# Convolutional softmax attention, causal linear attention and top-2 mixture of experts

A Trainium2 kernel in raw Bass, and a series of changes to it. Each change is traced through the code, then its result is given.

The five engine programs run side by side, and semaphores order them. A loop of `B + 2` = 10 steps pipelines eight images: each step runs convolutional attention on image `step`, linear attention on image `step - 1` and routing on image `step - 2`. Pool scatters every token's row, with its weight and destination, into `rows_x` by expert, and the vector engine builds `table`, which gives each block its first row and its expert. Then 39 blocks of 128 rows pass in 13 turns of three slots through load, transpose, the expert matmuls, SiLU, weighting and a scatter to `rows_y`. At the end the two rows of each token are loaded and added to `t2`.

## The inputs

The reference program's inputs, by name, type and shape:

~~~text
x: float32 [8, 128, 16, 16]
L0_conv_wq: float32 [64, 128]
L0_conv_bq: float32 [64]
L0_conv_wk: float32 [64, 128]
L0_conv_bk: float32 [64]
L0_conv_wv: float32 [128, 128]
L0_conv_wkm: float32 [1, 128]
L0_conv_bkm: float32 [1]
L0_conv_gamma: float32 [1]
L1_attn_q_w: float32 [128, 128]
L1_attn_q_b: float32 [128]
L1_attn_k_w: float32 [128, 128]
L1_attn_k_b: float32 [128]
L1_attn_v_w: float32 [128, 128]
L1_attn_v_b: float32 [128]
L1_attn_out_w: float32 [128, 128]
L1_attn_out_b: float32 [128]
L1_ffn_router_w: float32 [128, 8]
L1_ffn_w1: float32 [8, 128, 256]
L1_ffn_w2: float32 [8, 256, 128]
L1_ffn_w3: float32 [8, 128, 256]
~~~

## The kernel

This version passes the check below. Parts that the changes do not touch are left out, as marked.

~~~python
from contextlib import ExitStack
import numpy as np
import concourse.bass as bass
from concourse import mybir
ALU = mybir.AluOpType
ACT = mybir.ActivationFunctionType
AX = mybir.AxisListType
F32 = mybir.dt.float32
BF16 = mybir.dt.bfloat16
I32 = mybir.dt.int32
U32 = mybir.dt.uint32
P = 128
B = 8
N = 256
T = N // P
NT = B * T
TOKENS = B * N
PROJ = 64
H = 8
D = P // H
E = 8
F = 256
FK = F // P
TOP_K = 2
LN_EPS = 1e-5
DEN_EPS = 1e-6
CAP = TOKENS + P
DUMMY = E * CAP
BLOCKS = TOP_K * TOKENS // P + E - 1
ROW = P + 2
W_COL, DEST_COL = P, P + 1
SKIP = 1 << 20
UNROLL = 3
TURNS = BLOCKS // UNROLL
assert BLOCKS % UNROLL == 0
PARTS = 4
C_ID = 0
C_COS = C_ID + P
C_EXPERT = C_COS + B * H
C_ECAP = C_EXPERT + E
C_HALF = C_ECAP + E
C_BLOCK = C_HALF + T
C_END = C_BLOCK + BLOCKS
V_QB, V_KB, V_CQB, V_CKB, V_GAMMA, V_END = range(6)
T_ROW, T_EXPERT, T_PAD = 0, BLOCKS, 2 * BLOCKS
T_END = T_PAD + E
def constants():
    f = np.zeros((P, C_END), np.float32)
    f[:, C_ID:C_ID + P] = np.eye(P)
    for gap in range(B):
        for h in range(H):
            f[h * D:(h + 1) * D, C_COS + gap * H + h] = np.cos(np.pi / 2 * gap / B)
    f[:, C_EXPERT:C_EXPERT + E] = np.arange(E)
    f[:, C_ECAP:C_ECAP + E] = np.arange(E) * CAP
    f[:, C_HALF:C_HALF + T] = -0.5
    f[:, C_BLOCK:C_BLOCK + BLOCKS] = np.arange(BLOCKS)
    before = np.triu(np.ones((P, P), np.float32), 1)
    both = np.concatenate([before, np.ones((P, P), np.float32)], axis=1)
    dest = (np.arange(TOP_K)[None, None, :] * TOKENS + np.arange(P)[:, None, None] * NT
            + np.arange(NT)[None, :, None])
    return f, both, dest.reshape(P, NT * TOP_K).astype(np.float32)
def hybrid_block(nc, x_ch, x_tok, w_conv, w_lin, w_router, w13, w2, vecs, bias_rows, cst_f, cst_tri, cst_dest,
                 out):
    ctx = ExitStack()
    with ctx:
        def sb(name, shape, dt=F32):
            return ctx.enter_context(nc.sbuf_tensor(name, shape, dt))
        def sem(name):
            return ctx.enter_context(nc.semaphore(name))
        rows_x = nc.dram_tensor("rows_x", [E * CAP + P, ROW], F32, kind="Internal").ap()
        rows_y = nc.dram_tensor("rows_y", [TOP_K * TOKENS, P], F32, kind="Internal").ap()
        X = sb("X", [P, B, N])
        XT = sb("XT", [P, B, T, P])
        WC = sb("WC", [P, 2 * (PROJ + 1) + P])
        WL = sb("WL", [P, 4 * P])
        WR = sb("WR", [P, E])
        W13 = sb("W13", [P, E * 2 * F])
        W2 = sb("W2", [P, E * FK * P])
        VEC = sb("VEC", [P, V_END])
        BR = sb("BR", [65, 2 * P])
        CF = sb("CF", [P, C_END])
        TRI32 = sb("TRI32", [P, 2 * P])
        TRI = sb("TRI", [P, 2 * P], BF16)
        DEST = sb("DEST", [P, NT * TOP_K])
        wq, wk, wv = WC[:, 0:PROJ + 1], WC[:, PROJ + 1:2 * PROJ + 2], WC[:, 2 * PROJ + 2:]
        lq, lk, lv, lo = (WL[:, n * P:(n + 1) * P] for n in range(4))
        ident = CF[:, C_ID:C_ID + P]
        b_part = [sb(f"b_part{n}", [65, 2 * P], BF16) for n in range(3)]
        b_rest = [sb(f"b_rest{n}", [65, 2 * P]) for n in range(2)]
        BIAS = sb("BIAS", [65, 2 * P], BF16)
        ONES = sb("ONES", [65, P], BF16)
        vb_row, ob_row = BIAS[:, 0:P], BIAS[:, P:2 * P]
        cqb8 = sb("cqb8", [PROJ + 1, 1])
        cq = sb("cq", [PROJ + 1, 2, N])
        ck = sb("ck", [PROJ + 1, 2, N])
        cv = sb("cv", [P, 2, T, P])
        nmax = sb("nmax", [P, 2, T])
        rsum = sb("rsum", [P, 2, T])
        rinv = sb("rinv", [P, T])
        gsc = sb("gsc", [P, T])
        prob = sb("prob", [P, T, N])
        probT = sb("probT", [P, T, N])
        t1 = sb("t1", [P, 2, T, P])
        st1 = sb("st1", [P, T, 6])
        mv1 = sb("mv1", [P, T, 2])
        ve1 = sb("ve1", [P, T])
        rs1 = sb("rs1", [P, T])
# ... lines 108 to 118 left out
        attT = sb("attT", [P, N])
        t2 = sb("t2", [P, NT, P])
        st2 = sb("st2", [P, T, 6])
        mv2 = sb("mv2", [P, T, 2])
        ve2 = sb("ve2", [P, T])
        rs2 = sb("rs2", [P, T])
        xrow = sb("xrow", [P, NT, TOP_K, ROW])
        x2T = sb("x2T", [P, N])
        top = sb("top", [P, T, 8])
# ... lines 128 to 131 left out
        wfirst = sb("wfirst", [P, T])
        chosen = sb("chosen", [P, T, TOP_K])
        mask = sb("mask", [P, T * TOP_K, E])
        hits = sb("hits", [P, T, E], BF16)
        seen = sb("seen", [P, NT + 1, E], BF16)
        base = sb("base", [P, T, E])
        where = sb("where", [P, T * TOP_K, E])
        slot = sb("slot", [P, NT * TOP_K], I32)
        cnt = sb("cnt", [1, E])
        up = sb("up", [1, E], I32)
        nbi = sb("nbi", [1, E], I32)
        nblk = sb("nblk", [1, E])
        one8 = sb("one8", [1, E])
# ... lines 145 to 151 left out
        row_f = sb("row_f", [1, BLOCKS])
        table = sb("table", [1, T_END], I32)
        pad = sb("pad", [P, ROW])
        xb = sb("xb", [P, UNROLL, ROW])
# ... lines 156 to 159 left out
        hidT = sb("hidT", [P, UNROLL, FK, P])
        yb = sb("yb", [P, UNROLL, P])
        goes = sb("goes", [P, UNROLL], I32)
        y1 = sb("y1", [P, NT, P])
        y2 = sb("y2", [P, NT, P])
        ps = ctx.enter_context(nc.psum_tensor("ps", [P, 8, 512], F32))
        bank = lambda n: ps[:, n, :]
# ... lines 167 to 233 left out
        gap_done = sem("gap_done")
        eg_done = sem("eg_done")
        w_done = sem("w_done")
        hits_done = sem("hits_done")
        rank_done = sem("rank_done")
        slot_done = sem("slot_done")
        scattered = sem("scattered")
        cnt_done = sem("cnt_done")
        table_done = sem("table_done")
        pads_stored = sem("pads_stored")
        dve = sem("dve")
        xb_loaded = [sem(f"xb_loaded{n}") for n in range(UNROLL)]
        xbT_done = sem("xbT_done")
        xbT_read = sem("xbT_read")
        gu_done = sem("gu_done")
        gate_done = sem("gate_done")
        hid_done = sem("hid_done")
        hT_done = sem("hT_done")
        hT_read = sem("hT_read")
        yb_done_pe = sem("yb_done_pe")
        yb_done = sem("yb_done")
        goes_done = sem("goes_done")
        taken = sem("taken")
        store_turns = sem("store_turns")
        yb_stored = [sem(f"yb_stored{n}") for n in range(UNROLL)]
        y_loaded = [sem(f"y_loaded{n}") for n in range(4)]
        sum_done = sem("sum_done")
        out_stored = sem("out_stored")
        block = ctx.enter_context(nc.Block())
        rows_y_v = rows_y.rearrange("(c p t) d -> c p t d", c=TOP_K, p=P)
        @block.sync
        def _(sp):
            sp.dma_start(X[:, 0, :], x_ch[:, 0, :]).then_inc(ld_x[0], 16)
            sp.dma_start(WC[:, :], w_conv).then_inc(ld_conv, 16)
            sp.dma_start(VEC[:, :], vecs).then_inc(ld_vec, 16)
            sp.dma_start(CF[:, :], cst_f).then_inc(ld_cst, 16)
            sp.dma_start(XT[:, 0, :, :], x_tok[:, 0, :, :]).then_inc(ld_x[0], 16)
            sp.dma_start(BR[:, :], bias_rows).then_inc(ld_bias, 16)
            sp.dma_start(WL[:, :], w_lin).then_inc(ld_lin, 16)
            sp.dma_start(WR[:, :], w_router).then_inc(ld_lin, 16)
            sp.dma_start(TRI32[:, :], cst_tri).then_inc(ld_tri, 16)
            sp.dma_start(DEST[:, :], cst_dest).then_inc(ld_dest, 16)
            for i in range(1, B):
                sp.dma_start(X[:, i, :], x_ch[:, i, :]).then_inc(ld_x[i], 16)
                sp.dma_start(XT[:, i, :, :], x_tok[:, i, :, :]).then_inc(ld_x[i], 16)
            sp.dma_start(W13[:, :], w13).then_inc(ld_w13, 16)
            sp.dma_start(W2[:, :], w2).then_inc(ld_w13, 16)
# ... lines 281 to 286 left out
            sp.wait_ge(pads_stored, 16 * (E + 1))
            sp.wait_ge(scattered, 16 * NT * TOP_K)
            def load(s, n, used=None):
                row = sp.value_load(table[0:1, bass.ds(s, 1)], min_val=0, max_val=DUMMY)
                if used is not None:
                    sp.wait_ge(xbT_done, used)
                    sp.wait_ge(taken, used)
                sp.dma_start(xb[:, n, :], rows_x[bass.ds(row, P), :]).then_inc(xb_loaded[n], 16)
            for n in range(UNROLL):
                load(n, n)
            with sp.Fori(1, TURNS) as turn:
                for n in range(UNROLL):
                    s = turn * UNROLL + n
                    load(s, n, s - UNROLL + 1)
            for n in range(UNROLL):
                sp.wait_ge(yb_stored[n], 16 * TURNS)
            for q in range(PARTS):
                a, b = q * NT // PARTS, (q + 1) * NT // PARTS
                sp.dma_start(y1[:, a:b, :], rows_y_v[0, :, a:b, :]).then_inc(y_loaded[q], 16)
                sp.dma_start(y2[:, a:b, :], rows_y_v[1, :, a:b, :]).then_inc(y_loaded[q], 16)
            for q in range(PARTS):
                a, b = q * NT // PARTS, (q + 1) * NT // PARTS
                sp.wait_ge(sum_done, q + 1)
                sp.dma_start(out[:, a:b, :], y2[:, a:b, :]).then_inc(out_stored, 16)
            sp.wait_ge(out_stored, 16 * PARTS)
        @block.gpsimd
        def _(pool):
            pool.memset(pad[:, 0:DEST_COL], 0.0).then_inc(pad_ready, 1)
            pool.memset(pad[:, DEST_COL:ROW], float(SKIP)).then_inc(pad_ready, 1)
            pool.wait_ge(ld_dest, 16)
            pool.tensor_copy(xrow[:, :, :, DEST_COL].rearrange("p t c -> p (t c)"),
                             DEST[:, :]).then_inc(dest_ready, 1)
            def rstd_lin(i):
                pool.wait_ge(ve1_done, i + 1)
                if i >= 1:
                    pool.wait_ge(xn_done, 2 * i)
                pool.tensor_tensor(rs1[:, :], ve1[:, :], CF[:, C_HALF:C_HALF + T], ALU.pow).then_inc(rs1_done, 1)
            def rstd_ffn(i):
                pool.wait_ge(ve2_done, i + 1)
                if i >= 1:
                    pool.wait_ge(xrow_done, 2 * i)
                pool.tensor_tensor(rs2[:, :], ve2[:, :], CF[:, C_HALF:C_HALF + T], ALU.pow).then_inc(rs2_done, 1)
            def products(i):
                pool.wait_ge(lqk_read, 2 * (i + 1))
                if i >= 1:
                    pool.wait_ge(sc_done, i)
                pool.tensor_tensor(qk[:, 0:i + 1, :], kT[:, 0:i + 1, :],
                                   qT[:, :].unsqueeze(1).broadcast_to([P, i + 1, N]), ALU.mult).then_inc(qk_done, 1)
            def scatter(i):
                pool.wait_ge(slot_done, i + 1)
                pool.wait_ge(w_done, 2 * (i + 1))
                pool.wait_ge(xrow_done, 2 * (i + 1))
                pool.wait_ge(dest_ready, 1)
                for t in range(T * i, T * i + T):
                    for c in range(TOP_K):
                        g = t * TOP_K + c
                        pool.indirect_dma_start(rows_x, bass.IndirectOffsetOnAxis(ap=slot[:, g:g + 1], axis=0),
                                                xrow[:, t, c, :], None, bounds_check=DUMMY + P - 1,
                                                oob_is_err=False).then_inc(scattered, 16)
            for step in range(B + 2):
                i, j, k = step, step - 1, step - 2
                if 0 <= j < B:
                    products(j)
                if 0 <= k < B:
                    scatter(k)
                if i < B:
                    rstd_lin(i)
                if 0 <= j < B:
                    rstd_ffn(j)
            last_row = pool.to_reg(TOP_K * TOKENS - 1)
            def store(n, count):
                pool.wait_ge(goes_done, count)
                pool.wait_ge(yb_done, count)
                pool.sem_inc(store_turns, 1)
                pool.indirect_dma_start(
                    rows_y, bass.IndirectOffsetOnAxis(ap=goes[:, n:n + 1], axis=0),
                    yb[:, n, :], None, bounds_check=last_row,
                    oob_is_err=False).then_inc(yb_stored[n], 16)
            with pool.Fori(0, TURNS) as turn:
                for n in range(UNROLL):
                    store(n, turn * UNROLL + n + 1)
        @block.scalar
        def _(act):
            act.wait_ge(ld_vec, 16)
            act.mul(cqb8[:, :], VEC[0:PROJ + 1, V_CQB:V_CQB + 1], PROJ ** -0.5).then_inc(cqb_ready, 1)
            def conv_qk(i):
                b = i % 2
                act.wait_ge(cqk_done, i + 1)
                if i == 0:
                    act.wait_ge(cqb_ready, 1)
                if i >= 2:
                    act.wait_ge(sim_done, i - 1)
                    act.wait_ge(co_done, i - 1)
                act.activation(cq[:, b, :], ps_cqk[0:PROJ + 1, 0, :], ACT.Identity, bias=cqb8[:, :],
                               scale=PROJ ** -0.5).then_inc(cqk_read, 1)
                act.activation(ck[:, b, :], ps_cqk[0:PROJ + 1, 1, :], ACT.Identity,
                               bias=VEC[0:PROJ + 1, V_CKB:V_CKB + 1]).then_inc(cqk_read, 1)
                act.wait_ge(cv_done, i + 1)
                act.activation(cv[:, b, :, :], ps_cv, ACT.Copy).then_inc(cv_read, 1)
            def conv_exp(i):
                b = i % 2
                act.wait_ge(max_done, i + 1)
                if i >= 1:
                    act.wait_ge(pT_done, i)
                for t in range(T):
                    act.activation(prob[:, t, :], ps_sim[:, t, :], ACT.Exp, bias=nmax[:, b, t:t + 1],
                                   accum_out=rsum[:, b, t:t + 1]).then_inc(exp_done, 1)
            def conv_pT(i):
                act.wait_ge(pT_done, i + 1)
                if i >= 1:
                    act.wait_ge(co_done, i)
                act.activation(probT[:, :, :], ps_pT, ACT.Copy).then_inc(pT_read, 1)
            def lin_xT(i):
                act.wait_ge(xT_done, i + 1)
                if i >= 1:
                    act.wait_ge(lv_done, i)
                act.activation(xnT[:, :], ps_xT, ACT.Copy).then_inc(xT_read, 1)
            def lin_qkv(i):
                act.wait_ge(lqk_done, i + 1)
                if i >= 1:
                    act.wait_ge(qk_done, i)
                act.activation(qT[:, :], ps_qk[:, 0, :], ACT.Relu, bias=VEC[:, V_QB:V_QB + 1]).then_inc(lqk_read, 1)
                act.activation(kT[:, i, :], ps_qk[:, 1, :], ACT.Relu, bias=VEC[:, V_KB:V_KB + 1]).then_inc(lqk_read, 1)
                act.wait_ge(lv_done, i + 1)
                act.activation(vt[:, i, :].rearrange("p (t c) -> p t c", t=T), ps_v, ACT.Copy).then_inc(lv_read, 1)
            def lin_aT(i):
                act.wait_ge(aT_done, i + 1)
                if i >= 1:
                    act.wait_ge(y_done, i)
                act.activation(attT[:, :], ps_aT, ACT.Copy).then_inc(aT_read, 1)
            def route_xT(i):
                act.wait_ge(x2T_done, i + 1)
                if i >= 1:
                    act.wait_ge(log_done, i)
                act.activation(x2T[:, :], ps_x2T, ACT.Copy).then_inc(x2T_read, 1)
            def route_exp(i):
                act.wait_ge(gap_done, i + 1)
                if i >= 1:
                    act.wait_ge(w_done, 2 * i)
                act.activation(eg[:, :], gap[:, :], ACT.Exp).then_inc(eg_done, 1)
            for step in range(B + 2):
                i, j, k = step, step - 1, step - 2
                if i < B:
                    conv_qk(i)
                if 0 <= j < B:
                    lin_xT(j)
                if i < B:
                    conv_exp(i)
                if 0 <= j < B:
                    lin_qkv(j)
                if 0 <= k < B:
                    route_xT(k)
                if i < B:
                    conv_pT(i)
                if 0 <= k < B:
                    route_exp(k)
                if 0 <= j < B:
                    lin_aT(j)
            def turn_x(s, n, count):
                act.wait_ge(xbT_done, count)
                act.activation(xbT[:, n, :], ps_xbT, ACT.Copy).then_inc(xbT_read, 1)
            def silu(s, n, count):
                act.wait_ge(gu_done, count)
                act.activation(gate[:, n, :], ps_gu[n][:, 0:F], ACT.Silu).then_inc(gate_done, 1)
            turn_x(0, 0, 1)
            turn_x(1, 1, 2)
            silu(0, 0, 1)
            turn_x(2, 2, 3)
            silu(1, 1, 2)
            def step_of(s, n, base):
                m = (n + 2) % UNROLL
                act.wait_ge(gu_done, base + n)
                turn_x(s + 2, m, base + n + 3)
                act.wait_ge(hid_done, base + n - 1)
                silu(s + 1, (n + 1) % UNROLL, base + n + 2)
            for n in (1, 2):
                act.wait_ge(gu_done, n)
                turn_x(n + 2, (n + 2) % UNROLL, n + 3)
                if n >= 2:
                    act.wait_ge(hid_done, n - 1)
                silu(n + 1, (n + 1) % UNROLL, n + 2)
            with act.Fori(1, TURNS - 1) as turn:
                for n in range(UNROLL):
                    step_of(turn * UNROLL + n, n, turn * UNROLL)
            last = (TURNS - 1) * UNROLL
            step_of(last, 0, last)
# ... lines 473 to 475 left out
        def _(pe):
# ... lines 477 to 489 left out
            def conv_scores(i):
                b = i % 2
                pe.wait_ge(cqk_read, 2 * (i + 1))
                if i >= 1:
                    pe.wait_ge(exp_done, 2 * i)
                for t in range(T):
                    last = pe.matmul(ps_sim[:, t, :], cq[:, b, t * P:(t + 1) * P], ck[:, b, :], start=True, stop=True)
                last.then_inc(sim_done, 1)
            def conv_turn(i):
                if i == 0:
                    pe.wait_ge(ld_cst, 16)
                pe.wait_ge(exp_done, 2 * (i + 1))
                for k in range(T):
                    for t in range(T):
                        last = pe.transpose(ps_pT[:, k, t * P:(t + 1) * P], prob[:, t, k * P:(k + 1) * P], ident)
                last.then_inc(pT_done, 1)
            def conv_out(i):
                b = i % 2
                pe.wait_ge(pT_read, i + 1)
                pe.wait_ge(cv_read, i + 1)
                for t in range(T):
                    for k in range(T):
                        last = pe.matmul(ps_co[:, t, :], probT[:, k, t * P:(t + 1) * P], cv[:, b, k, :],
                                         start=(k == 0), stop=(k == T - 1))
                last.then_inc(co_done, 1)
            def lin_turn(i):
                pe.wait_ge(xn_done, 2 * (i + 1))
                if i >= 1:
                    pe.wait_ge(aT_read, i)
                for t in range(T):
                    last = pe.transpose(ps_xT[:, t * P:(t + 1) * P], xn[:, t, :], ident)
                last.then_inc(xT_done, 1)
# ... lines 522 to 536 left out
            def lin_scores(i):
                pe.wait_ge(qk_done, i + 1)
                if i >= 1:
                    pe.wait_ge(sco_done, i)
                for j in range(i + 1):
                    heads = CF[:, C_COS + (i - j) * H:C_COS + (i - j + 1) * H]
                    for t in range(T):
                        last = pe.matmul(ps_sc[:, j, t * H:(t + 1) * H], qk[:, j, t * P:(t + 1) * P], heads,
                                         start=True, stop=True)
                last.then_inc(sc_done, 1)
            def lin_out_turn(i):
                pe.wait_ge(att_done, i + 1)
                for t in range(T):
                    last = pe.transpose(ps_aT[:, t * P:(t + 1) * P], num[:, 0, t * P:(t + 1) * P], ident)
                last.then_inc(aT_done, 1)
            def lin_out(i):
                pe.wait_ge(aT_read, i + 1)
                pe.wait_ge(lv_read, i + 1)
                for t in range(T):
                    pe.matmul(ps_y[:, t, :], attT[:, t * P:(t + 1) * P], lo, start=True, stop=False)
                    last = pe.matmul(ps_y[:, t, :], ONES[:, :], ob_row, start=False, stop=True)
                last.then_inc(y_done, 1)
            def route_turn(i):
                pe.wait_ge(xrow_done, 2 * (i + 1))
                if i >= 1:
                    pe.wait_ge(slot_done, i)
                for t in range(T):
                    last = pe.transpose(ps_x2T[:, t * P:(t + 1) * P], xrow[:, i * T + t, 0, 0:P], ident)
                last.then_inc(x2T_done, 1)
            def route_logits(i):
                pe.wait_ge(x2T_read, i + 1)
                for t in range(T):
                    last = pe.matmul(ps_log[:, t, :], x2T[:, t * P:(t + 1) * P], WR[:, :], start=True, stop=True)
                last.then_inc(log_done, 1)
            def route_rank(i):
                pe.wait_ge(hits_done, 3 * (i + 1))
                pe.wait_ge(tri_ready, 1)
                for t in range(T):
                    pe.matmul(ps_rank[:, t, :], TRI[:, 0:P], hits[:, t, :], start=True, stop=False)
                    last = pe.matmul(ps_rank[:, t, :], TRI[:, P:2 * P], seen[:, i * T + t, :], start=False, stop=True)
                last.then_inc(rank_done, 1)
            for step in range(B + 2):
                i, j, k = step, step - 1, step - 2
                if i < B:
                    conv_proj(i)
# ... lines 582 to 588 left out
                    route_turn(k)
                    route_logits(k)
                if i < B:
                    conv_turn(i)
                if 0 <= j < B:
                    lin_scores(j)
                if 0 <= k < B:
                    route_rank(k)
                if i < B:
                    conv_out(i)
                if 0 <= j < B:
                    lin_out_turn(j)
                    lin_out(j)
            pe.wait_ge(slot_done, B)
            pe.matmul(ps_cnt, TRI[:, P:P + 1], seen[:, NT, :], start=True, stop=True).then_inc(cnt_done, 1)
            def turn_x(s, n, count, before):
                if before is not None:
                    pe.wait_ge(xbT_read, before)
                pe.wait_ge(xb_loaded[n], count)
                pe.transpose(ps_xbT, xb[:, n, 0:P], ident).then_inc(xbT_done, 1)
            def expert(s):
                return pe.value_load(table[0:1, bass.ds(T_EXPERT + s, 1)], min_val=0, max_val=E - 1)
            def gate_up(s, n, count, before):
                e = expert(s)
                if before is not None:
                    pe.wait_ge(hid_done, before)
                pe.wait_ge(xbT_read, count)
                pe.matmul(ps_gu[n], xbT[:, n, :], W13[:, bass.ds(e * (2 * F), 2 * F)], start=True, stop=True)\
                  .then_inc(gu_done, 1)
            def turn_h(s, n, count, before):
                if before is not None:
                    pe.wait_ge(hT_read, before)
                pe.wait_ge(hid_done, count)
                for k in range(FK):
                    last = pe.transpose(ps_hT[:, k, :], hid[:, n, k * P:(k + 1) * P], ident)
                last.then_inc(hT_done, 1)
            def down(s, n, count, before):
                e = expert(s)
                if before is not None:
                    pe.wait_ge(yb_done, before)
                pe.wait_ge(hT_read, count)
                for k in range(FK):
                    last = pe.matmul(ps_yb, hidT[:, n, k, :], W2[:, bass.ds(e * (FK * P) + k * P, P)],
                                     start=(k == 0), stop=(k == FK - 1))
                last.then_inc(yb_done_pe, 1)
            pe.wait_ge(ld_w13, 32)
            pe.wait_ge(table_done, 1)
            turn_x(0, 0, 16, None)
            turn_x(1, 1, 16, 1)
            gate_up(0, 0, 1, None)
            def step_of(s, n, turn, first=False, last=False):
                if not (last and n >= 1):
                    turn_x(s + 2, (n + 2) % UNROLL, (turn + (1 if n == 0 else 2)) * 16, s + 2)
                if not (last and n == 2):
                    gate_up(s + 1, (n + 1) % UNROLL, s + 2, None if first and n < 2 else s - 1)
                turn_h(s, n, s + 1, None if first and n == 0 else s)
                if not (first and n == 0):
                    down(s - 1, (n + 2) % UNROLL, s, None if first and n == 1 else s - 1)
            for n in range(UNROLL):
                step_of(n, n, 0, first=True)
            with pe.Fori(1, TURNS - 1) as turn:
                for n in range(UNROLL):
                    step_of(turn * UNROLL + n, n, turn)
            for n in range(UNROLL):
                step_of((TURNS - 1) * UNROLL + n, n, TURNS - 1, last=True)
            down(BLOCKS - 1, UNROLL - 1, BLOCKS, BLOCKS - 1)
        @block.vector
        def _(dv):
            links = [0]
            def link(ins):
                links[0] += 1
                ins.then_inc(dve, 1)
                dv.wait_ge(dve, links[0])
# ... lines 662 to 680 left out
            def conv_max(i):
                dv.wait_ge(sim_done, i + 1)
                if i >= 2:
                    dv.wait_ge(exp_done, 2 * (i - 1))
                dv.tensor_reduce(nmax[:, i % 2, :], ps_sim, AX.X, ALU.max, negate=True).then_inc(max_done, 1)
            def conv_add(i):
                b = i % 2
                dv.wait_ge(exp_done, 2 * (i + 1))
                link(dv.reciprocal(rinv[:, :], rsum[:, b, :]))
                link(dv.tensor_scalar(gsc[:, :], rinv[:, :], VEC[:, V_GAMMA:V_GAMMA + 1], None, ALU.mult))
                dv.wait_ge(co_done, i + 1)
                dv.wait_ge(ld_x[i], 32)
# ... lines 693 to 702 left out
            def norm_stats(x, st, mv, ve, done):
                for t in range(T):
                    last = dv.bn_stats(st[:, t, :], x[:, t, :])
                link(last)
                for t in range(T):
                    last = dv.bn_aggr(mv[:, t, :], st[:, t, :])
                link(last)
                dv.tensor_scalar(ve[:, :], mv[:, :, 1], LN_EPS, None, ALU.add).then_inc(done, 1)
            def lin_norm(i):
                dv.wait_ge(rs1_done, i + 1)
                if i >= 1:
                    dv.wait_ge(xT_done, i)
                for t in range(T):
                    dv.tensor_scalar(xn[:, t, :], t1[:, i % 2, t, :], mv1[:, t, 0:1], rs1[:, t:t + 1],
                                     ALU.subtract, ALU.mult).then_inc(xn_done, 1)
            def lin_weights(i):
                dv.wait_ge(sc_done, i + 1)
                sc = ps_sc[:, 0:i + 1, :]
                link(dv.tensor_reduce(den[:, :], sc.rearrange("p j g -> p g j"), AX.X, ALU.add))
                link(dv.tensor_scalar(denm[:, :], den[:, :], DEN_EPS, None, ALU.max))
                link(dv.reciprocal(dinv[:, :], denm[:, :]))
                dv.tensor_tensor(sco[:, 0:i + 1, :], sc, dinv[:, :].unsqueeze(1).broadcast_to([P, i + 1, T * H]),
                                 ALU.mult).then_inc(sco_done, 1)
# ... lines 726 to 740 left out
            def lin_add(i):
                dv.wait_ge(y_done, i + 1)
                x = t2[:, i * T:(i + 1) * T, :]
                dv.tensor_tensor(x, ps_y, t1[:, i % 2, :, :], ALU.add).then_inc(t2_done, 1)
                dv.wait_ge(t2_done, i + 1)
                if i >= 1:
                    dv.wait_ge(rs2_done, i)
                norm_stats(x, st2, mv2, ve2, ve2_done)
            def route_norm(i):
                dv.wait_ge(rs2_done, i + 1)
                for t in range(T):
                    dv.tensor_scalar(xrow[:, i * T + t, :, 0:P],
                                     t2[:, i * T + t, :].unsqueeze(1).broadcast_to([P, TOP_K, P]),
                                     mv2[:, t, 0:1], rs2[:, t:t + 1], ALU.subtract, ALU.mult).then_inc(xrow_done, 1)
            def route_top(i):
# ... lines 756 to 764 left out
                link(last)
                link(dv.tensor_copy(chosen[:, :, :], topi[:, :, 0:TOP_K]))
                g = T * TOP_K
                link(dv.tensor_tensor(mask[:, :, :],
                                      CF[:, C_EXPERT:C_EXPERT + E].unsqueeze(1).broadcast_to([P, g, E]),
                                      chosen[:, :, :].rearrange("p t c -> p (t c)").unsqueeze(2).broadcast_to([P, g, E]),
                                      ALU.is_equal))
                m = mask[:, :, :].rearrange("p (t c) e -> p t c e", c=TOP_K)
                if i >= 1:
                    dv.wait_ge(rank_done, i)
# ... lines 775 to 780 left out
            def route_weights(i):
                dv.wait_ge(eg_done, i + 1)
                link(dv.tensor_scalar(eg1[:, :], eg[:, :], 1.0, None, ALU.add))
                link(dv.reciprocal(wfirst[:, :], eg1[:, :]))
                tiles = xrow[:, i * T:(i + 1) * T, :, :]
                dv.tensor_copy(tiles[:, :, 0, W_COL], wfirst[:, :]).then_inc(w_done, 1)
                dv.tensor_tensor(tiles[:, :, 1, W_COL], eg[:, :], wfirst[:, :], ALU.mult).then_inc(w_done, 1)
            def route_slots(i):
                dv.wait_ge(rank_done, i + 1)
                link(dv.tensor_tensor(base[:, :, :], ps_rank,
                                      CF[:, C_ECAP:C_ECAP + E].unsqueeze(1).broadcast_to([P, T, E]), ALU.add))
                link(dv.tensor_tensor(where[:, :, :].rearrange("p (t c) e -> p t c e", c=TOP_K),
                                      mask[:, :, :].rearrange("p (t c) e -> p t c e", c=TOP_K),
                                      base[:, :, :].unsqueeze(2).broadcast_to([P, T, TOP_K, E]), ALU.mult))
                g = T * TOP_K
                with nc.allow_low_precision(reason="whole numbers below 2 ** 24, summed in float32"):
                    dv.tensor_reduce(slot[:, i * g:(i + 1) * g], where[:, :, :], AX.X, ALU.add).then_inc(slot_done, 1)
            for step in range(B + 2):
                i, j, k = step, step - 1, step - 2
                if 0 <= j < B:
                    lin_norm(j)
# ... lines 802 to 819 left out
            link(dv.tensor_copy(cnt[:, :], ps_cnt))
            link(dv.tensor_scalar(up[:, :], cnt[:, :], float(P - 1), None, ALU.add))
            link(dv.tensor_scalar(nbi[:, :], up[:, :], P.bit_length() - 1, None, ALU.logical_shift_right))
            link(dv.tensor_copy(nblk[:, :], nbi[:, :]))
            link(dv.tensor_tensor_scan(ends[:, :], one8[:, :], nblk[:, :], 0.0, ALU.mult, ALU.add))
# ... lines 825 to 829 left out
            link(dv.tensor_reduce(exp_f[:, :], past[:, :, :], AX.X, ALU.add))
            link(dv.tensor_reduce(first_f[:, :], skipped[:, :, :], AX.X, ALU.add))
            link(dv.tensor_tensor(rel_f[:, :], turn_of, first_f[:, :], ALU.subtract))
            link(dv.tensor_scalar(relp_f[:, :], rel_f[:, :], float(P), None, ALU.mult))
            link(dv.scalar_tensor_tensor(out=row_f[:, :], in0=exp_f[:, :], scalar=float(CAP), in1=relp_f[:, :],
                                         op0=ALU.mult, op1=ALU.add))
            dv.tensor_tensor(table[:, T_PAD:T_PAD + E], cnt[:, :], CF[0:1, C_ECAP:C_ECAP + E], ALU.add)
            dv.tensor_scalar(table[:, T_EXPERT:T_EXPERT + BLOCKS], exp_f[:, :], float(E - 1), None, ALU.min)
            dv.tensor_scalar(table[:, T_ROW:T_ROW + BLOCKS], row_f[:, :], float(DUMMY), None, ALU.min)\
              .then_inc(table_done, 1)
            def hidden(n, count):
                dv.wait_ge(gate_done, count)
                dv.tensor_tensor(hid[:, n, :], gate[:, n, :], ps_gu[n][:, F:2 * F], ALU.mult).then_inc(hid_done, 1)
            def hidden_T(n, count):
                dv.wait_ge(hT_done, count)
                dv.tensor_copy(hidT[:, n, :, :], ps_hT).then_inc(hT_read, 1)
            def weigh(n, count, stored):
                dv.wait_ge(yb_done_pe, count)
                if stored is not None:
                    dv.wait_ge(yb_stored[n], stored)
                dv.wait_ge(taken, count)
                dv.tensor_copy(goes[:, n:n + 1], wd[:, n, 1:2]).then_inc(goes_done, 1)
                dv.tensor_scalar(yb[:, n, :], ps_yb, wd[:, n, 0:1], None, ALU.mult).then_inc(yb_done, 1)
            def take(n, count, weighed=None):
                if weighed is not None:
                    dv.wait_ge(goes_done, weighed)
                    dv.wait_ge(yb_done, weighed)
                dv.wait_ge(xb_loaded[n], count)
                dv.tensor_copy(wd[:, n, :], xb[:, n, W_COL:ROW]).then_inc(taken, 1)
            def step_of(s, n, turn, first=False, last=False):
                hidden(n, s + 1)
                hidden_T(n, s + 1)
                if not (first and n == 0):
                    stored = (turn if n >= 1 else turn - 1) * 16
                    weigh((n + 2) % UNROLL, s, None if first else stored)
                if not (last and n >= 1):
                    take((n + 2) % UNROLL, (turn + (1 if n == 0 else 2)) * 16, None if first and n == 0 else s)
            take(0, 16)
            take(1, 16)
            for n in range(UNROLL):
                step_of(n, n, 0, first=True)
            with dv.Fori(1, TURNS - 1) as turn:
                for n in range(UNROLL):
                    step_of(turn * UNROLL + n, n, turn)
            for n in range(UNROLL):
                step_of((TURNS - 1) * UNROLL + n, n, TURNS - 1, last=True)
            weigh(UNROLL - 1, BLOCKS, (TURNS - 1) * 16)
            for q in range(PARTS):
                a, b = q * NT // PARTS, (q + 1) * NT // PARTS
                dv.wait_ge(y_loaded[q], 32)
                link(dv.tensor_tensor(y1[:, a:b, :], y1[:, a:b, :], t2[:, a:b, :], ALU.add))
                dv.tensor_tensor(y2[:, a:b, :], y1[:, a:b, :], y2[:, a:b, :], ALU.add).then_inc(sum_done, 1)
def kernel(x, L0_conv_wq, L0_conv_bq, L0_conv_wk, L0_conv_bk, L0_conv_wv, L0_conv_wkm, L0_conv_bkm, L0_conv_gamma,
           L1_attn_q_w, L1_attn_q_b, L1_attn_k_w, L1_attn_k_b, L1_attn_v_w, L1_attn_v_b, L1_attn_out_w,
           L1_attn_out_b, L1_ffn_router_w, L1_ffn_w1, L1_ffn_w2, L1_ffn_w3):
    import concourse.bacc as bacc
    from concourse.bass_utils import run_bass_kernel_spmd
    x3 = np.asarray(x).reshape(B, P, N)
    zero_col = np.zeros((P, 1), np.float32)
    vecs = np.zeros((P, V_END), np.float32)
    vecs[:, V_QB], vecs[:, V_KB] = L1_attn_q_b, L1_attn_k_b
    vecs[0:PROJ, V_CQB], vecs[PROJ, V_CQB] = L0_conv_bq, PROJ ** 0.5
    vecs[0:PROJ, V_CKB], vecs[PROJ, V_CKB] = L0_conv_bk, L0_conv_bkm[0]
    vecs[:, V_GAMMA] = L0_conv_gamma[0]
    bias_rows = np.zeros((65, 2 * P), np.float32)
    bias_rows[::32] = np.concatenate([L1_attn_v_b, L1_attn_out_b])
    cst_f, cst_tri, cst_dest = constants()
    w13 = np.concatenate([L1_ffn_w1, L1_ffn_w3], axis=2)
    arrays = {
        "x_ch": x3.transpose(1, 0, 2),
        "x_tok": x3.reshape(B, P, T, P).transpose(3, 0, 2, 1),
        "w_conv": np.concatenate([np.asarray(L0_conv_wq).T, zero_col, np.asarray(L0_conv_wk).T,
                                  np.asarray(L0_conv_wkm).T, np.asarray(L0_conv_wv).T], axis=1),
        "w_lin": np.concatenate([np.asarray(w).T for w in (L1_attn_q_w, L1_attn_k_w, L1_attn_v_w, L1_attn_out_w)],
                                axis=1),
        "w_router": np.asarray(L1_ffn_router_w),
        "w13": w13.transpose(1, 0, 2).reshape(P, E * 2 * F),
        "w2": np.asarray(L1_ffn_w2).reshape(E, FK, P, P).transpose(2, 0, 1, 3).reshape(P, E * FK * P),
        "vecs": vecs,
        "bias_rows": bias_rows,
# ... lines 910 to 912 left out
    }
    arrays = {f"in_{n}": np.ascontiguousarray(a) for n, a in arrays.items()}
    nc = bacc.Bacc("TRN2", target_bir_lowering=False, num_devices=1)
    args = [nc.dram_tensor(n, a.shape, mybir.dt.from_np(a.dtype), kind="ExternalInput").ap()
            for n, a in arrays.items()]
    args.append(nc.dram_tensor("out_tok", (P, NT, P), F32, kind="ExternalOutput").ap())
    hybrid_block(nc, *args)
    r = run_bass_kernel_spmd(nc, [arrays], core_ids=[0])
    got = r.results[0]["out_tok"]
    return got.reshape(P, B, T, P).transpose(1, 3, 2, 0).reshape(B, P, 16, 16)
~~~

## The check

Each version is built for the chip and then run in the instruction-level simulator with its race detector on. The run must end, and the outputs must be finite and agree with the reference within bounds. A version can fail by a data race (a PSUM bank conflict among them), a semaphore race, a deadlock, NaN or inf, wrong values, a read of memory that it has not written, or a refusal by the build. The simulator fills memory that was never written with NaN and refuses most reads of bytes that still belong to an earlier tile.

## Change 1, to the kernel above

This one passes the check and is taken as given; some later changes start from it.

~~~diff
--- before.py
+++ after.py
@@ -254,7 +254,6 @@
         yb_done = sem("yb_done")
         goes_done = sem("goes_done")
         taken = sem("taken")
-        store_turns = sem("store_turns")
         yb_stored = [sem(f"yb_stored{n}") for n in range(UNROLL)]
         y_loaded = [sem(f"y_loaded{n}") for n in range(4)]
         sum_done = sem("sum_done")
@@ -353,14 +352,12 @@
                     rstd_lin(i)
                 if 0 <= j < B:
                     rstd_ffn(j)
-            last_row = pool.to_reg(TOP_K * TOKENS - 1)
             def store(n, count):
                 pool.wait_ge(goes_done, count)
                 pool.wait_ge(yb_done, count)
-                pool.sem_inc(store_turns, 1)
                 pool.indirect_dma_start(
                     rows_y, bass.IndirectOffsetOnAxis(ap=goes[:, n:n + 1], axis=0),
-                    yb[:, n, :], None, bounds_check=last_row,
+                    yb[:, n, :], None, bounds_check=TOP_K * TOKENS - 1,
                     oob_is_err=False).then_inc(yb_stored[n], 16)
             with pool.Fori(0, TURNS) as turn:
                 for n in range(UNROLL):
@@ -613,6 +610,7 @@
                 if before is not None:
                     pe.wait_ge(hid_done, before)
                 pe.wait_ge(xbT_read, count)
+                e = expert(s)
                 pe.matmul(ps_gu[n], xbT[:, n, :], W13[:, bass.ds(e * (2 * F), 2 * F)], start=True, stop=True)\
                   .then_inc(gu_done, 1)
             def turn_h(s, n, count, before):
@@ -623,10 +621,10 @@
                     last = pe.transpose(ps_hT[:, k, :], hid[:, n, k * P:(k + 1) * P], ident)
                 last.then_inc(hT_done, 1)
             def down(s, n, count, before):
-                e = expert(s)
                 if before is not None:
                     pe.wait_ge(yb_done, before)
                 pe.wait_ge(hT_read, count)
+                e = expert(s)
                 for k in range(FK):
                     last = pe.matmul(ps_yb, hidT[:, n, k, :], W2[:, bass.ds(e * (FK * P) + k * P, P)],
                                      start=(k == 0), stop=(k == FK - 1))
~~~

## Change 2, to the kernel above

~~~diff
--- before.py
+++ after.py
@@ -357,10 +357,9 @@
             def store(n, count):
                 pool.wait_ge(goes_done, count)
                 pool.wait_ge(yb_done, count)
-                pool.sem_inc(store_turns, 1)
                 pool.indirect_dma_start(
                     rows_y, bass.IndirectOffsetOnAxis(ap=goes[:, n:n + 1], axis=0),
-                    yb[:, n, :], None, bounds_check=last_row,
+                    yb[:, n, :], None, bounds_check=TOP_K * TOKENS - 1,
                     oob_is_err=False).then_inc(yb_stored[n], 16)
             with pool.Fori(0, TURNS) as turn:
                 for n in range(UNROLL):
@@ -609,10 +608,10 @@
             def expert(s):
                 return pe.value_load(table[0:1, bass.ds(T_EXPERT + s, 1)], min_val=0, max_val=E - 1)
             def gate_up(s, n, count, before):
-                e = expert(s)
                 if before is not None:
                     pe.wait_ge(hid_done, before)
                 pe.wait_ge(xbT_read, count)
+                e = expert(s)
                 pe.matmul(ps_gu[n], xbT[:, n, :], W13[:, bass.ds(e * (2 * F), 2 * F)], start=True, stop=True)\
                   .then_inc(gu_done, 1)
             def turn_h(s, n, count, before):
@@ -623,10 +622,10 @@
                     last = pe.transpose(ps_hT[:, k, :], hid[:, n, k * P:(k + 1) * P], ident)
                 last.then_inc(hT_done, 1)
             def down(s, n, count, before):
-                e = expert(s)
                 if before is not None:
                     pe.wait_ge(yb_done, before)
                 pe.wait_ge(hT_read, count)
+                e = expert(s)
                 for k in range(FK):
                     last = pe.matmul(ps_yb, hidT[:, n, k, :], W2[:, bass.ds(e * (FK * P) + k * P, P)],
                                      start=(k == 0), stop=(k == FK - 1))
~~~

The change drops the `store_turns` increment from `store`, gives its `bounds_check` as a number instead of `last_row`, and moves `expert(s)` in `gate_up` and `down` from before the waits to after them. Two things are to be checked: whether the scatter to `rows_y` has the right bound in every loop turn, and whether `e` is loaded from a finished `table` before the matmul that uses it.

`last_row` is set once, before `pool.Fori(0, TURNS)`, to 2 * 2048 - 1 = 4095. The new argument is the same expression as a number, and nothing in it varies over the 13 turns or the three slots. `DEST` holds c * 2048 + p * 16 + t, whose largest value is 2048 + 127 * 16 + 15 = 4095, the last row of `rows_y`. Pad rows carry 1048576 and fall outside the bound, so `oob_is_err=False` drops them. The increment taken out stood between the waits on `goes_done` and `yb_done` and the scatter, and no printed line waits for `store_turns`. Those waits, and the `yb_stored[n]` that `weigh` waits for, keep their counts.

The vector engine writes `table` in three pieces, and the last one carries `table_done`. PE runs `pe.wait_ge(table_done, 1)` ahead of the first `turn_x`, so every `value_load` of columns 39 to 77 follows it, on either side of the waits inside `gate_up` and `down`. Those waits concern `ps_gu`, `xbT`, `ps_yb` and `hidT`. In `gate_up` the load precedes the `W13` matmul, and in `down` it precedes both `W2` matmuls, so `e` comes from a finished table.

Verdict: it passes the check.

Result: the version passed the check.

## Change 3, to the kernel above

~~~diff
--- before.py
+++ after.py
@@ -58,7 +58,7 @@
     both = np.concatenate([before, np.ones((P, P), np.float32)], axis=1)
     dest = (np.arange(TOP_K)[None, None, :] * TOKENS + np.arange(P)[:, None, None] * NT
             + np.arange(NT)[None, :, None])
-    return f, both, dest.reshape(P, NT * TOP_K).astype(np.float32)
+    return f, both, dest.reshape(P, NT * TOP_K).astype(np.int32)
 def hybrid_block(nc, x_ch, x_tok, w_conv, w_lin, w_router, w13, w2, vecs, bias_rows, cst_f, cst_tri, cst_dest,
                  out):
     ctx = ExitStack()
@@ -81,7 +81,7 @@
         CF = sb("CF", [P, C_END])
         TRI32 = sb("TRI32", [P, 2 * P])
         TRI = sb("TRI", [P, 2 * P], BF16)
-        DEST = sb("DEST", [P, NT * TOP_K])
+        DEST = sb("DEST", [P, NT * TOP_K], I32)
         wq, wk, wv = WC[:, 0:PROJ + 1], WC[:, PROJ + 1:2 * PROJ + 2], WC[:, 2 * PROJ + 2:]
         lq, lk, lv, lo = (WL[:, n * P:(n + 1) * P] for n in range(4))
         ident = CF[:, C_ID:C_ID + P]
~~~

The change makes the host's destination constants int32 instead of float32 and declares the buffer `DEST` as `I32` to match. Two things are to be checked: whether the DRAM tensor `cst_dest` and `DEST` have the same dtype, so that the load is a plain copy, and whether `pool.tensor_copy` from `DEST` leaves the same float32 numbers in column `DEST_COL` of `xrow`.

`constants()` builds `dest` from `np.arange`, shape 128 by 16 by 2, and now returns it as int32. Each entry of `arrays` passes through `np.ascontiguousarray(a)`, and its DRAM tensor is declared with `mybir.dt.from_np(a.dtype)`, so the declared type follows the array's. `DEST` is `[P, NT * TOP_K]` in `I32`: 32 words of 4 bytes per partition, as many bytes as in float32. `sp.dma_start(DEST[:, :], cst_dest)` therefore moves int32 to int32. This matters on the sync queue, because the Trainium skill's page "DMA: Bandwidth & Descriptors" allows a cast during a DMA only from GpSimd.

`pool.tensor_copy` waits for `ld_dest` at 16, reads `DEST` as int32 and writes the float32 column `DEST_COL`. The values are c * 2048 + p * 16 + t, whole numbers from 0 to 4095. All lie far below 2 ** 24, so each has an exact float32 form and the column holds the numbers it held when the source was float32. `dest_ready` still rises on that copy, and `scatter` still waits for it. Later `goes` turns the same floats back into int32 row indices.

Verdict: it passes the check.

Result: the version passed the check.

## Change 4, on top of change 1

~~~diff
--- before.py
+++ after.py
@@ -343,15 +343,13 @@
                                                 xrow[:, t, c, :], None, bounds_check=DUMMY + P - 1,
                                                 oob_is_err=False).then_inc(scattered, 16)
             for step in range(B + 2):
-                i, j, k = step, step - 1, step - 2
-                if 0 <= j < B:
-                    products(j)
-                if 0 <= k < B:
-                    scatter(k)
-                if i < B:
-                    rstd_lin(i)
-                if 0 <= j < B:
-                    rstd_ffn(j)
+                if step < B:
+                    rstd_lin(step)
+                if 1 <= step <= B:
+                    products(step - 1)
+                    rstd_ffn(step - 1)
+                if step >= 2:
+                    scatter(step - 2)
             def store(n, count):
                 pool.wait_ge(goes_done, count)
                 pool.wait_ge(yb_done, count)
@@ -435,10 +433,10 @@
                     route_xT(k)
                 if i < B:
                     conv_pT(i)
+                if 0 <= j < B:
+                    lin_aT(j)
                 if 0 <= k < B:
                     route_exp(k)
-                if 0 <= j < B:
-                    lin_aT(j)
             def turn_x(s, n, count):
                 act.wait_ge(xbT_done, count)
                 act.activation(xbT[:, n, :], ps_xbT, ACT.Copy).then_inc(xbT_read, 1)
@@ -606,7 +604,6 @@
             def expert(s):
                 return pe.value_load(table[0:1, bass.ds(T_EXPERT + s, 1)], min_val=0, max_val=E - 1)
             def gate_up(s, n, count, before):
-                e = expert(s)
                 if before is not None:
                     pe.wait_ge(hid_done, before)
                 pe.wait_ge(xbT_read, count)
@@ -848,10 +845,7 @@
                 dv.wait_ge(taken, count)
                 dv.tensor_copy(goes[:, n:n + 1], wd[:, n, 1:2]).then_inc(goes_done, 1)
                 dv.tensor_scalar(yb[:, n, :], ps_yb, wd[:, n, 0:1], None, ALU.mult).then_inc(yb_done, 1)
-            def take(n, count, weighed=None):
-                if weighed is not None:
-                    dv.wait_ge(goes_done, weighed)
-                    dv.wait_ge(yb_done, weighed)
+            def take(n, count):
                 dv.wait_ge(xb_loaded[n], count)
                 dv.tensor_copy(wd[:, n, :], xb[:, n, W_COL:ROW]).then_inc(taken, 1)
             def step_of(s, n, turn, first=False, last=False):
@@ -861,7 +855,7 @@
                     stored = (turn if n >= 1 else turn - 1) * 16
                     weigh((n + 2) % UNROLL, s, None if first else stored)
                 if not (last and n >= 1):
-                    take((n + 2) % UNROLL, (turn + (1 if n == 0 else 2)) * 16, None if first and n == 0 else s)
+                    take((n + 2) % UNROLL, (turn + (1 if n == 0 else 2)) * 16)
             take(0, 16)
             take(1, 16)
             for n in range(UNROLL):
~~~

The change reorders the Pool step loop, puts `lin_aT` before `route_exp`, drops the first `expert(s)` load in `gate_up`, and removes the waits on `goes_done` and `yb_done` from `take`. Two things are to be checked: whether `ve1_done` can reach the count `rstd_lin(step)` needs before `products(step - 1)` runs, and whether `take` overwrites `wd` only after `weigh` has read it.

Pool opens step 1 with `rstd_lin(1)`, whose `pool.wait_ge(ve1_done, i + 1)` needs 2. `products(0)`, which raises `qk_done` to 1, stands behind it. `ve1` comes from the variance of `t1`, the first layer's output that `lin_norm` scales by `rs1`. Image 1's output needs `conv_out(1)`, for which `conv_add(1)` waits with `dv.wait_ge(co_done, i + 1)`, count 2. On PE, `lin_scores(0)` comes before `conv_out(1)` in step 1 and waits for `qk_done` at 1, which is 0. So `sc_done` stays 0 and `co_done` stays 1. `lin_weights(0)` needs the first at 1 and `conv_add(1)` the second at 2, so the vector engine stops at whichever comes first. `ve1_done` stays 1: Pool waits for the vector engine, it for PE, and PE for Pool.

`take` holds a second fault: `take(0, 32)` rewrites `wd[:, 0, :]` with no wait on the reads in `weigh`. Expert blocks begin only after the step loop, so the standstill is met first. `lin_aT` and `route_exp` first share a step at step 2, and the dropped load was a duplicate.

Verdict: it deadlocks.

Result: the version deadlocked.

~~~text
DeadlockException: Deadlock detected!
simulate(): machine quiescent with 18 timeline(s) still parked — deadlock:
  Core 0: DVE waits for PE, PE waits for PL, PL waits for DVE.
  The program has branches, so an instruction said to be still to come may never run.
  Core 0: DVE is stuck at I-1985 (TensorReduce, kernel.py:716): sc_done (Sem142) is 0 and must be >= 1. PE I-939 (Matmult, kernel.py:539) would add 1, but comes 1 instruction after I-938, where PE is stuck; 7 more instructions would add to it.
  Core 0: PE is stuck at I-938 (Matmult, kernel.py:539): qk_done (Sem141) is 0 and must be >= 1. PL I-346 (TensorTensor, kernel.py:332) would add 1, but comes 2 instructions after I-343, where PL is stuck; 7 more instructions would add to it.
~~~

## Change 5, on top of change 1

~~~diff
--- before.py
+++ after.py
@@ -606,7 +606,6 @@
             def expert(s):
                 return pe.value_load(table[0:1, bass.ds(T_EXPERT + s, 1)], min_val=0, max_val=E - 1)
             def gate_up(s, n, count, before):
-                e = expert(s)
                 if before is not None:
                     pe.wait_ge(hid_done, before)
                 pe.wait_ge(xbT_read, count)
@@ -861,7 +860,7 @@
                     stored = (turn if n >= 1 else turn - 1) * 16
                     weigh((n + 2) % UNROLL, s, None if first else stored)
                 if not (last and n >= 1):
-                    take((n + 2) % UNROLL, (turn + (1 if n == 0 else 2)) * 16, None if first and n == 0 else s)
+                    take((n + 2) % UNROLL, (turn + (1 if n == 0 else 2)) * 16)
             take(0, 16)
             take(1, 16)
             for n in range(UNROLL):
~~~

The change removes the first of the two `expert(s)` loads in `gate_up` and calls `take` without its third argument, so that `take` waits only on `xb_loaded[n]`. Two things are to be checked: whether the load left in `gate_up` sets `e` for block `s` before the matmul, and whether `weigh` has finished reading `wd[:, n, :]` when `take` writes it again.

In `gate_up` the load that stays stands after both waits and directly before the matmul. It reads column 39 + s of `table`, which PE may read since `pe.wait_ge(table_done, 1)`, and the matmul takes `W13` columns from `e * 512`. The load taken out read the same column, and its value was rebound before use. `e` is block `s`'s expert.

`step_of(1, 1, 0, first=True)` calls `weigh(0, 1, None)` and then `take(0, 32)`. `weigh` reads `wd[:, 0, 1:2]` into `goes` and `wd[:, 0, 0:1]` for `yb`, raising `goes_done` and `yb_done` to 1. `take` then writes both columns of `wd[:, 0, :]`. With `weighed` at `None` it skips the waits on those two counts and keeps `xb_loaded[0]` at 32. That load waited for `xbT_done` and `taken` at 1, and `taken` reached 1 with the first copy into the slot, which is older than `weigh`. The Trainium skill's page "VectorE: DVE Perf Modes" says the drain between vector operations is no data fence. No semaphore puts the read of `wd` by the `goes` copy before the write: a race on `wd`.

Verdict: it fails with a data race.

Result: the version failed with a data race.

~~~text
RaceCondition: Single-core race (core 0)
WRITE(wd) without proper synchronization with prior op READ(wd) which is DVE instruction #389, but this WRITE is only synchronized with DVE instructions through #387.
Prior Instruction I-2708 : DVE TensorCopy wait:S[taken]>=1 out=[dt.int32@goes_set:[[3, 128], [1, 1]]] in=[dt.float32@wd_set+1:[[6, 128], [1, 1]]]  update:S[goes_done]++1
Current Instruction I-2711 : DVE TensorCopy wait:S[xb_loaded0]>=32 out=[dt.float32@wd_set:[[6, 128], [1, 2]]] in=[dt.float32@xb_set+128:[[390, 128], [1, 2]]]  update:S[taken]++1
~~~
